# A change to a kernel

A Trainium2 kernel in raw Bass. Each change is traced through the code before it is run; then its result is given, and at the end why.

## The inputs

The reference program's inputs, by name, type and shape:

~~~text
x: float32 [50000, 128]
src: int32 [25000]
dst: int32 [25000]
edge_attr_32: float32 [25000, 32]
edge_attr_64: float32 [25000, 64]
edge_weight: float32 [25000]
L0_gnn_W: float32 [128, 128]
L0_gnn_att_src: float32 [4, 32]
L0_gnn_att_dst: float32 [4, 32]
L0_gnn_bias: float32 [128]
L0_gnn_gamma: float32 [128]
L0_gnn_beta: float32 [128]
L1_gnn_W_in: float32 [128, 128]
L1_gnn_b_in: float32 [128]
L1_gnn_Ws: float32 [3, 128, 128]
L1_gnn_bs: float32 [3, 128]
L2_gnn_Wq: float32 [128, 128]
L2_gnn_bq: float32 [128]
L2_gnn_Wk: float32 [128, 128]
L2_gnn_bk: float32 [128]
L2_gnn_Wv: float32 [128, 128]
L2_gnn_bv: float32 [128]
L2_gnn_We: float32 [32, 8]
L2_gnn_be: float32 [8]
L2_gnn_Wo: float32 [128, 128]
L2_gnn_bo: float32 [128]
L2_gnn_gamma: float32 [128]
L2_gnn_beta: float32 [128]
L3_gnn_Wq: float32 [128, 128]
L3_gnn_Wk: float32 [128, 128]
L3_gnn_Wv: float32 [128, 128]
L3_gnn_We: float32 [64, 128]
L3_gnn_gate: float32 [4]
L3_gnn_bias: float32 [128]
~~~

## The kernel

This version passes the check below. Parts that the changes do not touch are left out, as marked.

~~~python
from contextlib import ExitStack
import concourse.bass as bass
from concourse import mybir
F32 = mybir.dt.float32
I32 = mybir.dt.int32
U32 = mybir.dt.uint32
U8 = mybir.dt.uint8
ALU = mybir.AluOpType
ACT = mybir.ActivationFunctionType
AX = mybir.AxisListType
P = 128
D = 128
SUB = 4
CH = P * SUB
NODES, EDGES = 50000, 25000
RING = 5
SECT = 32
N_CH = -(-NODES // (2 * CH))
NT = N_CH * 2 * CH
ET = -(-EDGES // (2 * CH)) * 2 * CH
TILES = ET // P
E_CH = ET // CH
G_CH = -(-EDGES // CH)
GT = G_CH * CH
# ... lines 25 to 31 left out
def build(nc, x, src, dst, ea32, ea64, ew, w, out):
    ctx = ExitStack()
    def sb(name, shape, dt=F32):
        return ctx.enter_context(nc.sbuf_tensor(name, shape, dt))
    def dram(name, shape, dt=F32):
        return nc.dram_tensor(name, shape, dt, kind="Internal").ap()
    sems, handles = {}, []
    def S(name):
        if name not in sems:
            if len(sems) == len(handles):
                handles.append(ctx.enter_context(nc.semaphore(f"signal_{len(handles)}")))
            sems[name] = handles[len(sems)]
        return sems[name]
# ... lines 45 to 55 left out
    tables = [dram(f"table_{n}", [NT + rows, D]) for n, rows in (("xw0", ET), ("xw1", GT), ("xw2", GT), ("x2", GT), ("x3", GT))]
# ... lines 57 to 59 left out
    nst_row = dram("nst_row", [1, ET])
    nxt_row = dram("nxt_row", [1, ET])
    cnt_row, own_row = dram("cnt_row", [1, ET]), dram("own_row", [1, ET])
    z8, a8 = dram("z8", [8, ET]), dram("a8", [8, ET])
# ... lines 64 to 69 stand in the diff
    W0 = sb("W0", [P, D])
    WI0 = sb("WI0", [P, D])
    WS = [None, sb("WS1", [P, D]), sb("WS2", [P, D])]
# ... lines 73 to 85 left out
    q3_cols = sb("q3_cols", [P, 4])
# ... lines 87 to 95 left out
    ps = ctx.enter_context(nc.psum_tensor("ps", [P, 8, CH], F32))
# ... lines 97 to 100 left out
    def by_row(cols, width=D):
        return cols[:, :, None].to_broadcast([P, cols.shape[1], width])
    with ExitStack() as tmp:
        def tb(name, shape, dt=F32):
            return tmp.enter_context(nc.sbuf_tensor(name, shape, dt))
# ... lines 106 to 111 left out
        sums = tb("sums", [P, 6, 4])
# ... lines 113 to 121 left out
 (bs0c, w["L1_gnn_bs"][0]), (h2_bias, w["L1_gnn_bs"][1]),
                (bq, w["L2_gnn_bq"]), (bk, w["L2_gnn_bk"]), (bv, w["L2_gnn_bv"])]
        rows = [(bias0, w["L0_gnn_bias"]), (gamma0, w["L0_gnn_gamma"]), (beta0, w["L0_gnn_beta"]),
# ... lines 125 to 227 left out
                    V.tensor_reduce(sums[:, k, :], t.rearrange("p (h c) -> p h c", h=4), AX.X, ALU.add).then_inc(S("sums"), 1)
                V.tensor_reduce(We3s[0:64, :], We3[:].rearrange("p (h c) -> p h c", h=4), AX.X, ALU.add).then_inc(S("sums"), 1)
# ... lines 230 to 247 left out
    def ln_plan(n, stats, root, scale, apply):
        return {n + ".stats": (stats, f"{n}_st"), n + ".root": (root, n + "_sd"),
                n + ".scale": (scale, f"{n}_rs {n}_nm"), n + ".apply": (apply, n + "_out")}
# ... lines 251 to 265 left out
    def ln_apply(act, c, n, L, b, to, t):
        c.due(act, n + "_nm", L)
        for j in range(SUB):
            last = nc.scalar.activation(to[:, j * D:(j + 1) * D], t[:, j * D:(j + 1) * D], ACT.Identity,
# ... lines 270 to 273 left out
        def _(L, i=0):
            ln_root(act, step, n, L, B[L % len(B)])
        @step(n + ".apply")
        def _(L, i=0):
            ln_apply(act, step, n, L, B[L % len(B)], B[L % len(B)][to], B[L % len(B)][of])
    def ln_vector(v, step, B, n, of, ready):
        @step(n + ".stats")
        def _(L, i=0):
            ln_stats(v, step, n, L, B[L % len(B)], B[L % len(B)][of], ready)
        @step(n + ".scale")
        def _(L, i=0):
            ln_scale(v, step, n, L, B[L % len(B)])
    def row_pair(t, k):
        return t[:, 2 * k * D:(2 * k + 2) * D].rearrange("p (r f) -> p f r", r=2)
    def turn(pe, to, t, width=P):
        for j in range(SUB):
            last = nc.tensor.transpose(to[0:width, j * P:(j + 1) * P], t[:, j * width:(j + 1) * width], ident[:])
        return last
# ... lines 292 to 300 left out
        for n, width in (("st", 3 * SUB), ("sd", SUB), ("rs", SUB), ("nm", SUB)):
# ... lines 302 to 310 left out
    with ExitStack() as tmp:
# ... lines 312 to 314 left out
        xsT, xdT = ring("xsT", 2, (P, CH)), ring("xdT", 2, (P, CH))
# ... lines 316 to 326 left out
        T_XT, T_H, T_G, T_A, T_B, T_C, T_D = ps[:, 0, :], ps[:, 1, :], (ps[:, 2, :], ps[:, 3, :]), ps[:, 4, :], ps[:, 5, :], ps[:, 6, :], ps[:, 7, :]
# ... lines 328 to 333 left out
        def landed(eng, name, slots, c):
            eng.wait_ge(S(f"{name}{c % slots}"), 16 * (c // slots + 1))
# ... lines 336 to 421 left out
                    nc.tensor.matmul(T_H[0:8, :], att_dst[:], xdT[k % 2][:], start=False, stop=True).then_inc(S("z_ps"), 1)
# ... lines 423 to 705 left out
                b["M"] = stack.enter_context(nc.sbuf_tensor(f"M_{tag}_{k}", [P, CH + 1], F32))
                b["dn"] = stack.enter_context(nc.sbuf_tensor(f"dn_{tag}_{k}", [P, 32], F32))
                b["rd"] = stack.enter_context(nc.sbuf_tensor(f"rd_{tag}_{k}", [P, 32], F32))
# ... lines 709 to 724 left out
        def due(self, eng, name, L, back=0, each=1):
            if L >= back:
                eng.wait_ge(S(name), (L - back + 1) * each)
        def due_dma(self, eng, name, L, back=0):
            if L >= back:
                eng.wait_ge(S(f"{name}{(L - back) % RING}"), 16 * ((L - back) // RING + 1))
        def issue(self, name, L):
            if name not in self.names:
                self.names.append(name)
            return S(f"{name}{L % RING}")
# ... lines 735 to 738 left out
        def rows(self, table, L, base=NT):
            return table[base + L * CH:base + (L + 1) * CH, :].rearrange("(j p) f -> p j f", p=P)
        def cols(self, row, L, parts=P):
# ... lines 742 to 762 left out
        V = nc.vector
        b, before = hop.B[L % len(hop.B)], hop.before(L)
# ... lines 765 to 767 left out
        V.tensor_copy(b["M"][:, 0:1], before["M"][:, CH:CH + 1]).then_inc(S("M_first"), 1)
        step.due(v, "M_first", L)
        V.tensor_tensor_scan(b["M"][:, 1:CH + 1], b["pen"][:], limit, b["M"][:, 0:1], ALU.min, ALU.max).then_inc(S("M"), 1)
        step.due(v, "M", L)
        V.tensor_tensor(b["p"][:], score, b["M"][:, 1:CH + 1], ALU.subtract).then_inc(S("dz"), 1)
        V.tensor_tensor(b["F"][:], b["pen"][:], b["M"][:, 0:CH], ALU.min).then_inc(S("Dm0"), 1)
        step.due(v, "Dm0", L)
        V.tensor_tensor(b["F"][:], b["F"][:], b["M"][:, 1:CH + 1], ALU.subtract).then_inc(S("Dm"), 1)
# ... lines 776 to 781 left out
        V = nc.vector
        b, before = hop.B[L % len(hop.B)], hop.before(L)
        step.due(v, "p", L)
        step.due(v, ready, L)
        V.scalar_tensor_tensor(out=b["msg"][:], in0=value, scalar=bias, in1=b["p"][:],
                               op0=ALU.add, op1=ALU.mult).then_inc(S("msg"), 1)
        step.due(v, "F", L)
        step.due(v, "den", L, 1)
        V.tensor_tensor_scan(b["den"][:], b["F"][:], b["p"][:], before["den"][:, CH - 1:CH], ALU.mult, ALU.add).then_inc(S("den"), 1)
        step.due(v, "msg", L)
        step.due(v, "num", L, 1)
        V.tensor_tensor_scan(b["num"][:], b["F"][:], b["msg"][:], before["num"][:, CH - 1:CH], ALU.mult, ALU.add).then_inc(S("num"), 1)
# ... lines 794 to 798 left out
        V = nc.vector
        n = SUB * heads
        step.due(v, "den_rows", L)
        V.tensor_scalar(b["dn"][:, 0:n], den_r[:, 0:n], eps_den, None, ALU.add).then_inc(S("dn"), 1)
# ... lines 803 to 810 left out
    K = [ps[:, k, :] for k in range(8)]
    segments = ExitStack()
    same_seg = segments.enter_context(nc.sbuf_tensor("same_seg", [P, ET], U8))
    deg4, root4, dis4, inv4 = (segments.enter_context(nc.sbuf_tensor(n, [P, TILES], F32)) for n in ("deg4", "root4", "dis4", "inv4"))
    new_phase()
    with ExitStack() as tmp:
        W = ET // SECT
        def tile(name, width=W, parts=P):
# ... lines 819 to 857 left out
            def _(pool):
                nc.gpsimd.iota(number[:], pattern=[[1, W]], base=NT, channel_multiplier=W).then_inc(S("number"), 1)
# ... lines 860 to 886 left out
            def _(act):
                act.wait_ge(S("dz"), 1)
                nc.scalar.activation(z[:], z[:], ACT.Exp).then_inc(S("p"), 1)
                act.wait_ge(S("dzs"), 1)
                nc.scalar.activation(zs[:], zs[:], ACT.Exp).then_inc(S("p_self"), 1)
                act.wait_ge(S("deg4_in"), 16)
                nc.scalar.activation(root4[:], deg4[:], ACT.Sqrt, bias=1.0).then_inc(S("root4"), 1)
# ... lines 894 to 951 left out
                V.scalar_tensor_tensor(out=top[:], in0=penQ[:], scalar=carry[2][:, 0:1], in1=top[:], op0=ALU.min, op1=ALU.max).then_inc(S("maximum"), 1)
                v.wait_ge(S("maximum"), 1)
                V.tensor_tensor(z[:], z[:], top[:], ALU.subtract).then_inc(S("dz"), 1)
# ... lines 955 to 982 left out
                V.scalar_tensor_tensor(out=top[:], in0=top[:], scalar=1e-16, in1=zs[:], op0=ALU.add, op1=ALU.add).then_inc(S("den"), 1)
# ... lines 984 to 996 left out
    with ExitStack() as tmp:
# ... lines 998 to 1001 left out
        xsT, xdT, a_b, as_b, nst = (ring(n, 2) for n in ("xsT", "xdT", "a_b", "as_b", "nst"))
        xd, x1_b, num, t_b, xw_b = ring("xd", 3), ring("x1_b", 3), ring("num", 2), ring("t_b", 2), ring("xw_b", 3)
# ... lines 1004 to 1011 left out
        T_X, T_W = ps[:, 6, :], ps[:, 7, :]
# ... lines 1013 to 1018 left out
        def landed(eng, name, slots, c):
            eng.wait_ge(S(f"{name}{c % slots}"), 16 * (c // slots + 1))
# ... lines 1021 to 1026 left out
        with nc.Block() as block:
# ... lines 1028 to 1062 left out
            def _(pool):
                def read_map(t):
                    if t >= 4:
                        pool.wait_ge(pool_dma[f"map_read{t % 4}"], 16 * (t // 4))
                    pool.indirect_dma_start(out=slot_idx[:, t:t + 1], out_offset=None, in_=node_map,
                                            in_offset=bass.IndirectOffsetOnAxis(ap=src_idx[:, t:t + 1], axis=0),
                                            bounds_check=NT - 1, oob_is_err=False).then_inc(pool_dma[f"map_read{t % 4}"], 16)
                for t in range(TILES):
                    read_map(t)
                for k in range(4):
                    pool.wait_ge(pool_dma[f"map_read{k}"], 16 * len(range(k, TILES, 4)))
            @block.tensor
            def _(pe):
# ... lines 1076 to 1092 left out
                def xw_rows(c, h):
# ... lines 1094 to 1096 left out
                    for j in range(SUB):
                        last = nc.tensor.matmul(T_W[:, j * D:(j + 1) * D], x1T[h][:, j * P:(j + 1) * P], WI0[:],
# ... lines 1099 to 1101 left out
                for t in range(-1, N_P + 3):
# ... lines 1103 to 1115 left out
                    for h in range(2):
                        if live(t):
# ... lines 1118 to 1121 left out
                            for j in range(SUB):
                                last = nc.tensor.transpose(T_G[h][:, j * P:(j + 1) * P], cols[:, j, :], ident[:])
# ... lines 1124 to 1127 left out
            def _(act):
                def scaled_rows(c, h):
# ... lines 1130 to 1132 left out
                    for j in range(SUB):
                        k = (2 * c + h) * SUB + j
                        last = nc.scalar.activation(blocks(xw_b[c % 3])(4 * h + j), blocks(T_W)(j), ACT.Copy, scale=dis4[:, k:k + 1])
                    last.then_inc(S("xw"), 1)
                for t in range(N_P + 4):
# ... lines 1138 to 1155 left out
                    for h in range(2):
                        if live(t - 1):
# ... lines 1158 to 1160 left out
                            for k in range(4):
                                last = nc.scalar.activation(blocks(n_b)(4 * h + k), blocks(T_G[h])(k), ACT.Identity,
# ... lines 1163 to 1166 left out
                    for h in range(2):
                        if live(t - 2):
# ... lines 1169 to 1172 left out
                            for k in range(4 * h, 4 * h + 4):
                                last = nc.scalar.activation(blocks(x1_b[q % 3])(k), blocks(t_b[q % 2])(k), ACT.Identity,
# ... lines 1175 to 1179 left out
            def _(v):
# ... lines 1181 to 1192 left out
                def residual(q, h):
# ... lines 1194 to 1213 left out
                            V.tensor_tensor(half(a_b[t % 2], h), T_S[h], half(a_b[t % 2], h), ALU.mult).then_inc(S("msg"), 1)
# ... lines 1215 to 1220 left out
                        V.tensor_tensor_scan(num[t % 2][:], nst[t % 2][:], a_b[t % 2][:], num[(t - 1) % 2][:, W2 - 1:W2], ALU.mult, ALU.add).then_inc(S("num"), 1)
# ... lines 1222 to 1281 left out
    for layer in range(3):
        last_layer = layer == 2
        new_phase()
        with ExitStack() as tmp:
            def ring(name, n, width=CH):
                return [tmp.enter_context(nc.sbuf_tensor(f"{name}_g{layer}_{k}", [P, width], F32)) for k in range(n)]
# ... lines 1288 to 1291 left out
            T_X, T_O, T_W = (ps[:, 0, :], ps[:, 1, :]), (ps[:, 2, :], ps[:, 3, :]), (ps[:, 4, :], ps[:, 5, :])
            def live(c):
                return 0 <= c < G_CH
# ... lines 1295 to 1300 stand in the diff
                return (layer * ((N_CH + 1) // 2)) + k
            def edge_rows(table, c, base=NT):
                return table[base + c * CH:base + (c + 1) * CH, :].rearrange("(p j) f -> p (j f)", p=P)
            def landed(eng, name, slots, c):
                eng.wait_ge(S(f"{name}{c % slots}"), 16 * (c // slots + 1))
            def gather_count(c):
                return 16 * SUB * (layer * len(range(c % 6, G_CH, 6)) + c // 6 + 1)
# ... lines 1308 to 1314 stand in the diff
                            sp.dma_start(own[t % 4][:], edge_rows(tables[layer], t)).then_inc(S(f"own_in{t % 4}"), 16)
                        if last_layer and live(t):
# ... lines 1317 to 1320 left out
                        if k is not None:
                            if k >= 5:
                                landed(sp, "y_out", 5, k - 5)
                            sp.dma_start(y[k % 5][:], wide(tables[4], of_all(k))).then_inc(S(f"y_in{k % 5}"), 16)
                        k = node_chunk(t - 8)
# ... lines 1326 to 1331 stand in the diff
                            of = x2_e if last_layer else xw
                            sp.dma_start(edge_rows(tables[layer + 1], c), of[c % 3][:]).then_inc(S(f"stored{c % 3}"), 16)
                    for c in range(G_CH - 3, G_CH):
# ... lines 1335 to 1340 stand in the diff
                        if c >= 6:
                            pool.wait_ge(S("xsT_ps"), c - 5)
                        for j in range(SUB):
                            k = c * SUB + j
                            pool.indirect_dma_start(out=gs[c % 6][:, j * D:(j + 1) * D], out_offset=None, in_=tables[layer],
                                                    in_offset=bass.IndirectOffsetOnAxis(ap=slot_idx[:, k:k + 1], axis=0),
                                                    bounds_check=NT + GT - 1, oob_is_err=False).then_inc(pool_dma[f"gcn{c % 6}"], 16)
# ... lines 1348 to 1350 left out
                def _(pe):
                    for t in range(G_CH + 3):
                        if live(t):
# ... lines 1354 to 1356 left out
                            turn(pe, T_X[t % 2], gs[t % 6]).then_inc(S("xsT_ps"), 1)
                            pe.wait_ge(S("own_bias"), SUB * (t + 1))
# ... lines 1359 to 1364 stand in the diff
                            if last_layer:
                                if c >= 2:
                                    pe.wait_ge(S("v"), c - 1)
                                turn(pe, T_W[c % 2], hT[c % 3]).then_inc(S("h_ps"), 1)
                            else:
                                if c >= 2:
                                    pe.wait_ge(S("xw"), c - 1)
                                rows_times(pe, T_W[c % 2], hT[c % 3], WS[layer + 1]).then_inc(S("xw_ps"), 1)
                @block.scalar
                def _(act):
                    for t in range(G_CH + 8):
# ... lines 1376 to 1382 left out
                        if live(c) and not last_layer:
                            act.wait_ge(S("xw_ps"), c + 1)
                            if c >= 3:
                                landed(act, "stored", 3, c - 3)
                            for j in range(SUB):
                                k = c * SUB + j
# ... lines 1389 to 1394 stand in the diff
                            squares = y_st[k % 3].rearrange("p (j t) -> p j t", t=3)[:, :, 2]
                            nc.scalar.activation(y_sd[k % 3][:], squares, ACT.Sqrt, bias=eps[:, 0:1], scale=1.0 / D).then_inc(S("y_sd"), 1)
                        k = node_chunk(t - 6)
                        if k is not None:
                            act.wait_ge(S("y_nm"), k + 1)
                            for j in range(2 * SUB):
                                blk = y[k % 5][:, j * D:(j + 1) * D]
                                last = nc.scalar.activation(blk, blk, ACT.Identity, scale=y_rs[k % 3][:, j:j + 1], bias=y_nm[k % 3][:, j:j + 1])
                            last.then_inc(S("y"), 1)
# ... lines 1404 to 1409 left out
                        if live(c) and last_layer:
# ... lines 1411 to 1413 left out
                            for j in range(SUB):
                                last = nc.scalar.activation(x2_e[c % 3][:, j * D:(j + 1) * D], v_b[c % 3][:, j * D:(j + 1) * D], ACT.Identity,
# ... lines 1416 to 1418 left out
                def _(v):
# ... lines 1420 to 1422 left out
                    for t in range(G_CH + 7):
# ... lines 1424 to 1470 left out
                        if live(q) and last_layer:
# ... lines 1472 to 1475 left out
                            for j in range(SUB):
                                k = q * SUB + j
                                last = V.scalar_tensor_tensor(out=v_b[q % 3][:, j * D:(j + 1) * D], in0=T_W[q % 2][:, j * D:(j + 1) * D], scalar=dis4[:, k:k + 1],
                                                              in1=x1_e[q % 8][:, j * D:(j + 1) * D], op0=ALU.mult, op1=ALU.add)
                            last.then_inc(S("v"), 1)
                        q = t - 5
                        if live(q) and last_layer:
                            v.wait_ge(S("rs"), q + 1)
                            mean = st[q % 3].rearrange("p (j t) -> p j t", t=3)[:, :, 1]
                            V.scalar_tensor_tensor(out=nm[q % 3][:], in0=mean, scalar=-1.0, in1=rs[q % 3][:],
# ... lines 1486 to 1510 stand in the diff
                **ln_plan("f", 474, 490, 516, 522), "scatter": (540, "")}
        new_phase()
        with ExitStack() as tmp:
            hop = Line(tmp, f"t{kind}", plan, lag, "xsT pen kb qk p F den num msg xo " + ("xdT w" if kind == 2 else "own u x4"),
# ... lines 1515 to 1529 stand in the diff
                q_rows = tmp.enter_context(nc.sbuf_tensor("q_rows", [1, P + 1], F32))
                def sections(rows):
                    return rows.rearrange("h (s e) -> (h s) e", s=SECT)
            with nc.Block() as block:
# ... lines 1534 to 1547 stand in the diff
                        sp.wait_ge(S("q_edges"), 16)
                    @step("load")
                    def _(L):
                        b = B[L % RING]
                        if kind == 2:
# ... lines 1553 to 1559 stand in the diff
                            sp.dma_start(b["eaT"][65:69, :], q_edges[:, L * CH:(L + 1) * CH]).then_inc(step.issue("q_in", L), 16)
                            sp.dma_start(rows4(b["own"][:]), hop.rows(table, L)).then_inc(step.issue("own_in", L), 16)
                    if kind == 2:
                        @step("store")
# ... lines 1564 to 1571 stand in the diff
                    @step("gather")
                    def _(L):
                        for name in ["xsT_ps"] + ["xdT_ps", "xo", "x2b"] * (kind == 2):
                            step.due(pool, name, L, RING)
                        hop.gather(pool, L)
                    if kind == 3:
                        @step("scatter")
                        def _(L):
                            step.due(pool, "f_out", L)
                            for t in range(SUB):
                                k = L * SUB + t
                                pool.indirect_dma_start(out=out, out_offset=bass.IndirectOffsetOnAxis(ap=end_idx[:, k:k + 1], axis=0),
                                                        in_=B[L % RING]["x4"][:, t * D:(t + 1) * D], in_offset=None,
                                                        bounds_check=NODES - 1, oob_is_err=False).then_inc(pool_dma[f"scattered{L % RING}"], 16)
# ... lines 1586 to 1590 left out
                @block.tensor
                def _(pe):
                    step = hop.steps()
# ... lines 1594 to 1601 stand in the diff
                        nc.tensor.transpose(K[4][0:1, 0:P], q_sum[:, 0:1], ident[:]).then_inc(S("q_first"), 1)
                        pe.wait_ge(S("q_rows"), 1)
                        nc.tensor.transpose(K[5][:, 0:1], q_rows[:, 1:P + 1], ident[0:1, 0:1]).then_inc(S("q_last"), 1)
# ... lines 1605 to 1621 stand in the diff
                        step.due(pe, "xsT", L)
                        if kind == 2:
                            step.due(pe, "xdT", L)
                            nc.tensor.matmul(K[0], Wk[:], b["xsT"][:], start=True, stop=True).then_inc(S("k_ps"), 1)
                            nc.tensor.matmul(K[1], Wq[:], b["xdT"][:], start=True, stop=True).then_inc(S("q_ps"), 1)
# ... lines 1627 to 1633 stand in the diff
                    @step("values")
                    def _(L):
                        step.due(pe, "msg", L, 1)
                        nc.tensor.matmul(K[3], (Wv if kind == 2 else Wv3)[:], B[L % RING]["xsT"][:], start=True, stop=True).then_inc(S("v_ps"), 1)
                    if kind == 2:
# ... lines 1639 to 1645 stand in the diff
                            b = B[L % RING]
                            step.due(pe, "qk", L)
                            nc.tensor.matmul(K[2], head_sum[:], b["qk"][:], start=False, stop=True).then_inc(S("z_ps"), 1)
                        @step("turn_rd")
                        def _(L):
                            step.due(pe, "rd_wide", L)
                            step.due(pe, "oT", L, 1)
                            turn(pe, K[4], B[L % RING]["rd_wide"]).then_inc(S("rdT_ps"), 1)
                        @step("rows_o")
                        def _(L):
                            step.due(pe, "oT", L)
                            step.due(pe, "h_res", L, 1)
                            rows_times(pe, K[7], B[L % RING]["xsT"], Wo).then_inc(S("wo_ps"), 1)
# ... lines 1659 to 1679 stand in the diff
                            step.due(pe, "divided", L, 1)
# ... lines 1681 to 1691 stand in the diff
                    @step("copy_xT")
                    def _(L):
                        b = B[L % RING]
                        step.due(act, "xsT_ps", L)
                        nc.scalar.copy(b["xsT"][:], K[0]).then_inc(S("xsT"), 1)
                        if kind == 2:
                            step.due(act, "xdT_ps", L)
# ... lines 1699 to 1706 stand in the diff
                        if kind == 2:
                            step.due(act, "k_ps", L)
                            nc.scalar.activation(b["kb"][:], K[0], ACT.Identity, bias=bk[:, 0:1]).then_inc(S("kb"), 1)
                        else:
                            step.due(act, "z_ps", L)
                            nc.scalar.mul(b["kb"][:], K[1], float(32.0 ** -0.5)).then_inc(S("kb"), 1)
                    @step("exps")
                    def _(L):
                        run_weights(act, step, B[L % RING], L)
                    if kind == 2:
                        @step("widen_rd")
                        def _(L):
                            b = B[L % RING]
                            step.due(act, "rd", L)
                            step.due(act, "qk", L)
                            nc.scalar.copy(b["rd_wide"].rearrange("p (n c) -> p n c", c=D // heads), by_row(b["rd"][:], D // heads)).then_inc(S("rd_wide"), 1)
                        @step("copy_q")
# ... lines 1724 to 1729 stand in the diff
                        @step("f.root")
                        def _(L):
                            ln_root(act, step, "f", L, B[L % RING])
                        @step("f.apply")
                        def _(L):
                            if L >= RING:
                                act.wait_ge(pool_dma[f"scattered{L % RING}"], 16 * SUB * (L // RING))
                            ln_apply(act, step, "f", L, B[L % RING], B[L % RING]["x4"], B[L % RING]["u"])
                    step.run()
                @block.vector
                def _(v):
                    V = nc.vector
                    step = hop.steps()
# ... lines 1743 to 1756 stand in the diff
                        V.tensor_scalar(q_sum[:], qn[:], -1.0, 1.0, ALU.mult, ALU.add).then_inc(S("q_end"), 1)
                        v.wait_ge(S("q_end"), 1)
                        v.wait_ge(S("q_slots_in"), 16)
                        V.tensor_tensor(qe[:], qe[:], q_sum[:], ALU.mult).then_inc(S("q_ends"), 1)
                        v.wait_ge(S("q_suf_ps"), 1)
                        V.tensor_copy(q_suf_row[:], K[3][0:1, 0:P]).then_inc(S("q_suf_row"), 1)
                        v.wait_ge(S("q_ends"), 1)
                        V.tensor_tensor_scan(back(q_sum), back(qn), back(qe), 0.0, ALU.mult, ALU.add).then_inc(S("q_bwd"), 1)
                        v.wait_ge(S("q_none"), 1)
                        v.wait_ge(S("q_suf_row"), 1)
                        v.wait_ge(S("q_first"), 1)
                        V.tensor_tensor_scan(back(q_rows[:, 0:P]), back(q_suf_row), back(K[4][0:1, 0:P]), 0.0, ALU.mult, ALU.add).then_inc(S("q_rows"), 1)
# ... lines 1769 to 1774 left out
                    def _(L):
                        b = B[L % RING]
                        step.due(v, "kb", L)
                        if kind == 2:
                            step.due(v, "q_ps", L)
                            V.scalar_tensor_tensor(out=b["qk"][:], in0=K[1], scalar=bq[:, 0:1], in1=b["kb"][:],
                                                   op0=ALU.add, op1=ALU.mult).then_inc(S("qk"), 1)
                        else:
                            V.scalar_tensor_tensor(out=b["qk"][:], in0=b["kb"][:], scalar=0.2, in1=b["kb"][:],
                                                   op0=ALU.mult, op1=ALU.max).then_inc(S("zl"), 1)
                    @step("maximum")
                    def _(L):
                        score = K[2] if kind == 2 else B[L % RING]["qk"][:]
                        run_maximum(v, step, hop, L, score, score, "z_ps" if kind == 2 else "zl")
# ... lines 1789 to 1802 stand in the diff
                            step.due(v, "rdT_ps", L)
                            step.due(v, "num", L)
                            V.tensor_tensor(b["xsT"][:], K[4], b["num"][:], ALU.mult).then_inc(S("oT"), 1)
                    else:
                        @step("divide")
                        def _(L):
                            b = B[L % RING]
                            divisor(v, step, b, L, K[5], heads, 1e-16)
                            divide(v, step, b, L, K[4], heads, b["o"])
                    if kind == 2:
                        @step("residual")
                        def _(L):
                            b = B[L % RING]
                            hop.due_gathered(v, L)
                            V.tensor_tensor(rows4(b["xo"][:]), rows4(b["own"][:]), each_row(bo), ALU.add).then_inc(S("xo"), 1)
                            V.tensor_tensor(rows4(b["w"][:]), rows4(b["own"][:]), each_row(beta2), ALU.add).then_inc(S("x2b"), 1)
                        @step("h_res")
                        def _(L):
                            b = B[L % RING]
                            step.due(v, "wo_ps", L)
                            step.due(v, "xo", L)
                            V.tensor_tensor(b["u"][:], K[7], b["xo"][:], ALU.add).then_inc(S("h_res"), 1)
                        ln_vector(v, step, B, "d", "u", "h_res")
                        @step("x3_pre")
                        def _(L):
                            b = B[L % RING]
                            step.due(v, "d_out", L)
                            V.tensor_tensor(rows4(b["v"][:]), rows4(b["v"][:]), each_row(gamma2), ALU.mult).then_inc(S("dg"), 1)
                            step.due(v, "dg", L)
                            step.due(v, "x2b", L)
                            V.tensor_tensor(b["u"][:], b["v"][:], b["w"][:], ALU.add).then_inc(S("x3_pre"), 1)
                        ln_vector(v, step, B, "e", "u", "x3_pre")
                    else:
                        @step("residual")
                        def _(L):
                            b = B[L % RING]
                            step.due_dma(v, "own_in", L)
                            V.tensor_tensor(rows4(b["xo"][:]), rows4(b["own"][:]), each_row(bias3), ALU.add).then_inc(S("xo"), 1)
                        @step("x4_pre")
                        def _(L):
                            b = B[L % RING]
                            step.due(v, "divided", L)
                            step.due(v, "xo", L)
# ... lines 1846 to 1855 stand in the diff
    import numpy as np
    from concourse import bacc
# ... lines 1858 to 1873 left out
        return nc.dram_tensor(name, list(a.shape), mybir.dt.from_np(a.dtype), kind="ExternalInput").ap()
# ... lines 1875 to 1880 left out
~~~

## The check

Each version is built for the chip and then run in the instruction-level simulator with its race detector on. The run must end, and the outputs must be finite and agree with the reference within bounds. A version can fail by a data race, a semaphore race, a deadlock, NaN or inf, wrong values, a read of memory that it has not written, or a refusal by the build. The simulator fills memory that was never written with NaN and refuses most reads of bytes that still belong to an earlier tile.

## Change 1, to the kernel above

~~~diff
--- before.py
+++ after.py
@@ -64,6 +64,7 @@
     xsT_d, xdT_d = dram("xsT_d", [P, ET]), dram("xdT_d", [P, ET])
     xd_rows = dram("xd_rows", [ET, D])
     q_slots, q_edges = dram("q_slots", [4, ET]), dram("q_edges", [4, ET])
+    eaT_d = dram("eaT_d", [96, ET])
     ident = sb("ident", [P, P])
     ones = sb("ones", [1, P])
     eps = sb("eps", [P, 1])
@@ -1295,6 +1296,15 @@
             y = [tmp.enter_context(nc.sbuf_tensor(f"y_g{layer}_{k}", [P, 2 * CH], F32)) for k in range(5)]
             y_st, y_sd, y_rs, y_nm = (ring(n, 3, k) for n, k in (("y_st", 24), ("y_sd", 8), ("y_rs", 8), ("y_nm", 8)))
             N_Y = (N_CH + 1 - layer) // 2 if layer < 2 else 0
+            ea_in = [tmp.enter_context(nc.sbuf_tensor(f"ea_in_g{layer}_{k}", [P, SUB, 96], F32)) for k in range(3)]
+            ea_t = [tmp.enter_context(nc.sbuf_tensor(f"ea_t_g{layer}_{k}", [96, CH], F32)) for k in range(2)]
+            T_E = ps[:, 6, :], ps[:, 7, :]
+            N_E = len(range(layer, G_CH, 3))
+            def ea_chunk(t):
+                return t // 3 if t % 3 == 1 and 0 <= t // 3 < N_E else None
+            def ea_rows(attr, k):
+                c = 3 * k + layer
+                return attr[c * CH:(c + 1) * CH, :].rearrange("(p j) f -> p j f", p=P)
             def node_chunk(t):
                 return t // 2 if t % 2 == 0 and 0 <= t // 2 < N_Y else None
             def of_all(k):
@@ -1308,7 +1318,7 @@
             with nc.Block() as block:
                 @block.sync
                 def _(sp):
-                    for t in range(G_CH + 8):
+                    for t in range(G_CH + 9):
                         if live(t):
                             if t >= 4:
                                 sp.wait_ge(S("own_ps"), t - 3)
@@ -1326,6 +1336,17 @@
                         if k is not None:
                             sp.wait_ge(S("y"), k + 1)
                             sp.dma_start(wide(out, of_all(k)), y[k % 5][:]).then_inc(S(f"y_out{k % 5}"), 16)
+                        k = ea_chunk(t)
+                        if k is not None:
+                            if k >= 3:
+                                sp.wait_ge(S("ea_ps"), k - 2)
+                            sp.dma_start(ea_in[k % 3][:, :, 0:32], ea_rows(ea32, k)).then_inc(S(f"ea_in{k % 3}"), 16)
+                            sp.dma_start(ea_in[k % 3][:, :, 32:96], ea_rows(ea64, k)).then_inc(S(f"ea_in{k % 3}"), 16)
+                        k = ea_chunk(t - 5)
+                        if k is not None:
+                            c = 3 * k + layer
+                            sp.wait_ge(S("ea_t"), k + 1)
+                            sp.dma_start(eaT_d[:, c * CH:(c + 1) * CH], ea_t[k % 2][:]).then_inc(S(f"ea_out{k % 2}"), 16)
                         c = t - (7 if last_layer else 4)
                         if live(c):
                             sp.wait_ge(S("x2" if last_layer else "xw"), c + 1)
@@ -1335,6 +1356,8 @@
                         landed(sp, "stored", 3, c)
                     for k in range(max(0, N_Y - 5), N_Y):
                         landed(sp, "y_out", 5, k)
+                    for k in range(N_E - 2, N_E):
+                        landed(sp, "ea_out", 2, k)
                 @block.gpsimd
                 def _(pool):
                     for c in range(G_CH):
@@ -1359,6 +1382,14 @@
                             if t >= 2:
                                 pe.wait_ge(S("with_self"), t - 1)
                             turn(pe, T_O[t % 2], own[t % 4]).then_inc(S("own_ps"), 1)
+                        k = ea_chunk(t - 2)
+                        if k is not None:
+                            pe.wait_ge(S(f"ea_in{k % 3}"), 32 * (k // 3 + 1))
+                            if k >= 2:
+                                pe.wait_ge(S("ea_t"), k - 1)
+                            for j in range(SUB):
+                                last = nc.tensor.transpose(T_E[k % 2][0:96, j * P:(j + 1) * P], ea_in[k % 3][:, j, :], ident[:])
+                            last.then_inc(S("ea_ps"), 1)
                         c = t - 2
                         if live(c):
                             pe.wait_ge(S("hT"), c + 1)
@@ -1389,6 +1420,13 @@
                                 last = nc.scalar.activation(xw[c % 3][:, j * D:(j + 1) * D], T_W[c % 2][:, j * D:(j + 1) * D], ACT.Copy,
                                                             scale=inv4[:, k:k + 1])
                             last.then_inc(S("xw"), 1)
+                        k = ea_chunk(t - 3)
+                        if k is not None:
+                            act.wait_ge(S("ea_ps"), k + 1)
+                            if k >= 2:
+                                landed(act, "ea_out", 2, k - 2)
+                            nc.scalar.copy(ea_t[k % 2].rearrange("f (p j) -> f j p", j=SUB),
+                                           T_E[k % 2][0:96, :].rearrange("f (j p) -> f j p", j=SUB)).then_inc(S("ea_t"), 1)
                         k = node_chunk(t - 4)
                         if k is not None:
                             act.wait_ge(S("y_st"), 4 * (k + 1))
@@ -1486,25 +1524,25 @@
                                                    op0=ALU.mult, op1=ALU.mult).then_inc(S("nm"), 1)
             all_meet()
     segments.close()
-    q_all = ctx.enter_context(nc.sbuf_tensor("q_all", [P, 4, 2 * P], F32))
     for kind in (2, 3):
         heads = 8 if kind == 2 else 4
         width = 32 if kind == 2 else 64
-        table, ea = tables[kind + 1], (ea32 if kind == 2 else ea64)
+        table, turned = tables[kind + 1], (eaT_d[0:32, :] if kind == 2 else eaT_d[32:96, :])
         if kind == 2:
             lag, plan = HOP4_LAG, {
-                "load": (1, "ea_in pen_in"), "residual": (130, "xo x2b"),
-                "turn_x": (20, "xsT_ps xdT_ps eaT_ps"), "copy_xT": (30, "xsT xdT eaT"), "products": (62, "k_ps q_ps"),
-                "values": (101, "v_ps"), "copy_z": (75, "kb"), "qk": (120, "qk"), "scores": (129, "z_ps"),
-                "maximum": (149, "M_first M dz Dm0 Dm"), "gather": (-420, ""), "exps": (181, "p F"),
-                "sums": (232, "msg den num"), "scores_e": (103, ""), "turn_sums": (242, "den_rows"), "divisor": (254, "dn rd"),
-                "widen_rd": (256, "rd_wide"), "turn_rd": (272, "rdT_ps"), "divide": (318, "oT"), "rows_o": (322, "wo_ps"), "h_res": (350, "h_res"),
-                **ln_plan("d", 356, 360, 388, 390), "x3_pre": (464, "dg x3_pre"), **ln_plan("e", 476, 499, 527, 534),
-                "store": (565, "stored"), "turn_q": (574, "x3T_ps"), "copy_q": (602, "x3T")}
+                "load": (1, "ea_in pen_in"), "residual": (129, "xo x2b"),
+                "turn_x": (-37, "xsT_ps xdT_ps"), "copy_xT": (62, "xsT xdT"), "products": (78, "k_ps q_ps"),
+                "values": (173, "v_ps"), "copy_z": (73, "kb"), "qk": (118, "qk"), "scores": (81, "z_ps"),
+                "maximum": (157, "M_first M dz Dm0 Dm"), "gather": (-420, ""), "exps": (172, "p F"),
+                "sums": (192, "msg den num"), "scores_e": (54, ""), "turn_sums": (218, "den_rows"), "divisor": (276, "dn rd"),
+                "widen_rd": (264, "rd_wide"), "turn_rd": (260, "rdT_ps"), "divide": (303, "oT"), "rows_o": (339, "wo_ps"), "h_res": (330, "h_res"),
+                **ln_plan("d", 400, 358, 425, 437), "x3_pre": (437, "dg x3_pre"), **ln_plan("e", 467, 483, 502, 509),
+                "store": (565, "stored"), "turn_q": (581, "x3T_ps"), "copy_q": (632, "x3T"),
+                "query": (648, "q3_ps"), "keep_q": (649, "q_kept"), "store_q": (655, "q_out")}
         else:
             lag, plan = HOP5_LAG, {
                 "load": (1, "ea_in pen_in ew_in q_in own_in"),
-                "turn_x": (72, "xsT_ps eaT_ps"), "copy_xT": (100, "xsT eaT"), "residual": (105, "xo"), "products": (136, "z_ps"),
+                "turn_x": (72, "xsT_ps"), "copy_xT": (100, "xsT"), "residual": (105, "xo"), "products": (136, "z_ps"),
                 "gather": (-420, ""), "values": (163, "v_ps"), "copy_z": (174, "kb"), "qk": (218, "zl"),
                 "maximum": (227, "M_first M dz Dm0 Dm"), "exps": (261, "p F"), "sums": (286, "msg den num"),
                 "turn_sums": (342, "den_rows"), "divide": (403, "dn rd divided"), "x4_pre": (416, "x4_pre"),
@@ -1515,15 +1553,16 @@
                       {"gs": (table, NT + GT, slot_idx), **({"own": (table, NT + GT, own_idx)} if kind == 2 else {})})
             B = hop.B
             for L, b in enumerate(B):
-                b["ea"] = tmp.enter_context(nc.sbuf_tensor(f"ea_{kind}_{L}", [P, SUB * width], F32))
                 b["eaT"] = tmp.enter_context(nc.sbuf_tensor(f"eaT_{kind}_{L}", [width + (1 if kind == 2 else 5), CH], F32))
                 if kind == 2:
                     b["rd_wide"], b["u"], b["v"], b["xn"] = b["kb"], b["F"], b["p"], b["msg"]
+                    b["q"] = tmp.enter_context(nc.sbuf_tensor(f"q_{L}", [4, CH], F32))
                 else:
                     b["o"] = b["kb"]
+            if kind == 2:
+                q_pad = tmp.enter_context(nc.sbuf_tensor("q_pad", [4, ET - GT], F32))
             if kind == 3:
                 SW = ET // SECT
-                q_turned = tmp.enter_context(nc.sbuf_tensor("q_turned", [P, 8, P], F32))
                 qn, qe, q_sum, q_suf = (tmp.enter_context(nc.sbuf_tensor(n, [P, SW], F32)) for n in ("qn", "qe", "q_sum", "q_suf"))
                 q_carry = tmp.enter_context(nc.sbuf_tensor("q_carry", [P, 1], F32))
                 q_suf_row = tmp.enter_context(nc.sbuf_tensor("q_suf_row", [1, P], F32))
@@ -1534,14 +1573,12 @@
                 @block.sync
                 def _(sp):
                     step = hop.steps()
+                    if kind == 2:
+                        sp.wait_ge(S("q_none"), 1)
+                        sp.dma_start(q_slots[:, GT:ET], q_pad[:]).then_inc(S("q_padded"), 16)
                     if kind == 3:
                         for h in range(4):
                             sp.dma_start(qn[h * SECT:(h + 1) * SECT, :], sections(nxt_row)).then_inc(S("next_in"), 16)
-                        sp.wait_ge(S("q_turned"), 2)
-                        for h in range(4):
-                            sp.dma_start(q_slots[h, 0:P * P].rearrange("(r p) -> r p", p=P), q_turned[:, 2 * h, :]).then_inc(S("q_slots"), 16)
-                            sp.dma_start(q_slots[h, P * P:ET].rearrange("(r p) -> r p", p=P), q_turned[0:TILES - P, 2 * h + 1, :]).then_inc(S("q_slots"), 16)
-                        sp.wait_ge(S("q_slots"), 128)
                         sp.dma_start(qe[:], sections(q_slots)).then_inc(S("q_slots_in"), 16)
                         sp.wait_ge(S("q_fix"), 1)
                         sp.dma_start(sections(q_edges), q_sum[:]).then_inc(S("q_edges"), 16)
@@ -1553,7 +1590,7 @@
                             step.due_dma(sp, "stored", L, RING)
                         else:
                             step.due(sp, "f_out", L, RING)
-                        sp.dma_start(b["ea"].rearrange("p (j f) -> p j f", j=SUB), hop.rows(ea, L, 0)).then_inc(step.issue("ea_in", L), 16)
+                        sp.dma_start(b["eaT"][0:width, :], turned[:, L * CH:(L + 1) * CH]).then_inc(step.issue("ea_in", L), 16)
                         sp.dma_start(b["pen"][:], hop.cols(pen_row, L)).then_inc(step.issue("pen_in", L), 16)
                         if kind == 3:
                             sp.dma_start(b["eaT"][64:65, :], hop.cols(ew, L, 1)).then_inc(step.issue("ew_in", L), 16)
@@ -1564,8 +1601,14 @@
                         def _(L):
                             step.due(sp, "e_out", L)
                             sp.dma_start(hop.rows(tables[4], L), rows4(B[L % RING]["xn"][:])).then_inc(step.issue("stored", L), 16)
+                        @step("store_q")
+                        def _(L):
+                            step.due(sp, "q_kept", L)
+                            sp.dma_start(q_slots[:, L * CH:(L + 1) * CH], B[L % RING]["q"][:]).then_inc(step.issue("q_out", L), 16)
                     step.run()
                     step.end_dmas(sp)
+                    if kind == 2:
+                        sp.wait_ge(S("q_padded"), 16)
                 @block.gpsimd
                 def _(pool):
                     step = hop.steps()
@@ -1594,8 +1637,6 @@
                     if kind == 2:
                         pe.wait_ge(S("be_row"), RING)
                     else:
-                        for k in range(8):
-                            nc.tensor.transpose(K[6 + k // 4][:, k % 4 * P:(k % 4 + 1) * P], q_all[:, k // 2, k % 2 * P:(k % 2 + 1) * P], ident[:]).then_inc(S("q_turned_ps"), 1)
                         pe.wait_ge(S("q_suf"), 1)
                         nc.tensor.transpose(K[3][0:1, 0:P], q_suf[:, 0:1], ident[:]).then_inc(S("q_suf_ps"), 1)
                         pe.wait_ge(S("q_bwd"), 1)
@@ -1605,17 +1646,12 @@
                     @step("turn_x")
                     def _(L):
                         b = B[L % RING]
-                        step.due_dma(pe, "ea_in", L)
                         step.due(pe, "kb" if kind == 2 else "xsT", L, 1)
                         hop.due_gathered(pe, L)
                         turn(pe, K[0], b["gs"]).then_inc(S("xsT_ps"), 1)
                         if kind == 2:
                             step.due(pe, "qk", L, 1)
                             turn(pe, K[1], b["own"]).then_inc(S("xdT_ps"), 1)
-                        step.due(pe, "M" if kind == 2 else "eaT", L, 1)
-                        if kind == 2:
-                            step.due(pe, "dz", L, 1)
-                        turn(pe, K[2], b["ea"], width).then_inc(S("eaT_ps"), 1)
                     @step("products")
                     def _(L):
                         b = B[L % RING]
@@ -1627,7 +1663,7 @@
                         else:
                             step.due(pe, "kb", L, 1)
                             nc.tensor.matmul(K[1], k3_rep[:], b["xsT"][:], start=True, stop=False)
-                            step.due(pe, "eaT", L)
+                            step.due_dma(pe, "ea_in", L)
                             step.due_dma(pe, "ew_in", L)
                             step.due_dma(pe, "q_in", L)
                             nc.tensor.matmul(K[1], we3_rep[:], b["eaT"][:], start=False, stop=True).then_inc(S("z_ps"), 1)
@@ -1639,7 +1675,9 @@
                         @step("scores_e")
                         def _(L):
                             b = B[L % RING]
-                            step.due(pe, "eaT", L)
+                            step.due_dma(pe, "ea_in", L)
+                            step.due(pe, "M", L, 1)
+                            step.due(pe, "dz", L, 1)
                             nc.tensor.matmul(K[2], we2_rep[:], b["eaT"][:], start=True, stop=False)
                         @step("scores")
                         def _(L):
@@ -1659,21 +1697,17 @@
                         @step("turn_q")
                         def _(L):
                             step.due(pe, "e_out", L)
-                            step.due(pe, "x3T", L, 1)
+                            step.due(pe, "q_kept", L, 1)
                             turn(pe, K[6], B[L % RING]["xn"]).then_inc(S("x3T_ps"), 1)
-                        def query_cols(L):
+                        @step("query")
+                        def _(L):
                             step.due(pe, "x3T", L)
-                            for j in range(SUB):
-                                last = nc.tensor.matmul(K[5][:, 32 + 4 * j:36 + 4 * j], B[L % RING]["xdT"][:, j * P:(j + 1) * P], q3_cols[:], start=True, stop=True)
-                            return last
+                            nc.tensor.matmul(K[6][0:4, :], q3_cols[:], B[L % RING]["xdT"][:], start=True, stop=True).then_inc(S("q3_ps"), 1)
                     @step("turn_sums")
                     def _(L):
                         b = B[L % RING]
                         if kind == 2:
                             step.due(pe, "rd", L, 1)
-                            step.due(pe, "q_kept", L, 4)
-                            if L >= 3:
-                                query_cols(L - 3)
                             step.due(pe, "den", L)
                         else:
                             step.due(pe, "num", L)
@@ -1681,11 +1715,6 @@
                             turn(pe, K[4], b["num"])
                         den_rows(pe, K[5], b["den"], sel8 if kind == 2 else sel4, heads).then_inc(S("den_rows"), 1)
                     step.run()
-                    if kind == 2:
-                        pe.wait_ge(S("rd"), G_CH)
-                        for L in range(G_CH - 3, G_CH):
-                            step.due(pe, "q_kept", L, 1)
-                            query_cols(L).then_inc(S("last_cols"), 1)
                 @block.scalar
                 def _(act):
                     step = hop.steps()
@@ -1699,8 +1728,6 @@
                             if L >= RING:
                                 act.wait_ge(S("q_kept"), L - RING + 1)
                             nc.scalar.copy(b["xdT"][:], K[1]).then_inc(S("xdT"), 1)
-                        step.due(act, "eaT_ps", L)
-                        nc.scalar.copy(b["eaT"][0:width, :], K[2][0:width, :]).then_inc(S("eaT"), 1)
                     @step("copy_z")
                     def _(L):
                         b = B[L % RING]
@@ -1724,6 +1751,11 @@
                         def _(L):
                             step.due(act, "x3T_ps", L)
                             nc.scalar.copy(B[L % RING]["xdT"][:], K[6]).then_inc(S("x3T"), 1)
+                        @step("keep_q")
+                        def _(L):
+                            step.due(act, "q3_ps", L)
+                            step.due_dma(act, "q_out", L, RING)
+                            nc.scalar.copy(B[L % RING]["q"][:], K[6][0:4, :]).then_inc(S("q_kept"), 1)
                         ln_act(act, step, B, "d", "v", "u")
                         ln_act(act, step, B, "e", "xn", "u")
                     else:
@@ -1743,14 +1775,10 @@
                     if kind == 2:
                         for b in B:
                             V.memset(b["eaT"][width:width + 1, :], 1.0).then_inc(S("be_row"), 1)
-                        V.memset(q_all[:], 0.0).then_inc(S("q_none"), 1)
-                        v.wait_ge(S("q_none"), 1)
+                        V.memset(q_pad[:], 0.0).then_inc(S("q_none"), 1)
                     else:
                         def back(t):
                             return t[:, ::-1]
-                        for k in range(2):
-                            v.wait_ge(S("q_turned_ps"), 4 * k + 4)
-                            V.tensor_copy(q_turned[:, 4 * k:4 * k + 4, :], K[6 + k].rearrange("p (k f) -> p k f", k=4)).then_inc(S("q_turned"), 1)
                         V.memset(q_rows[:], 0.0).then_inc(S("q_none"), 1)
                         v.wait_ge(S("next_in"), 64)
                         V.tensor_tensor_scan(back(q_suf), back(qn), back(qn), 1.0, ALU.mult, ALU.mult).then_inc(S("q_suf"), 1)
@@ -1789,14 +1817,10 @@
                     @step("sums")
                     def _(L):
                         run_sums(v, step, hop, L, K[3], bv[:, 0:1] if kind == 2 else 0.0, "v_ps")
-                    def keep_query(L):
-                        V.tensor_copy(q_all[:, :, SUB * L:SUB * L + SUB], K[5][:, 32:48].rearrange("p (j h) -> p h j", h=4)).then_inc(S("q_kept"), 1)
                     if kind == 2:
                         @step("divisor")
                         def _(L):
                             divisor(v, step, B[L % RING], L, K[5], heads, 1e-8)
-                            if L >= 3:
-                                keep_query(L - 3)
                         @step("divide")
                         def _(L):
                             b = B[L % RING]
@@ -1846,10 +1870,6 @@
                             V.tensor_tensor(b["u"][:], b["o"][:], b["xo"][:], ALU.add).then_inc(S("x4_pre"), 1)
                         ln_vector(v, step, B, "f", "u", "x4_pre")
                     step.run()
-                    if kind == 2:
-                        for L in range(G_CH - 3, G_CH):
-                            v.wait_ge(S("last_cols"), L - G_CH + 4)
-                            keep_query(L)
             all_meet()
     ctx.close()
 def kernel(**inputs):
~~~

### Trace

1. Hunks in order.
- `eaT_d`: DRAM [96, ET], new.
- Layer loop setup: `ea_in` x3 [P,4,96], `ea_t` x2 [96,CH], `T_E` = banks 6 and 7, `ea_chunk`, `ea_rows`.
- Layer sync: G_CH+9 trips; loads on `ea_in0..2`, stores on `ea_out0..1`, end waits.
- Layer PE: four transposes into `T_E`, `ea_ps`. Layer ACT: permuting copy, `ea_t`.
- Hop plan: `q_all` gone, `turned` replaces `ea`, kind 2 offsets retuned, steps `query`, `keep_q`, `store_q`.
- Hop buffers: `ea`, `q_turned` gone; `q` x5 and `q_pad` added.
- Hop sync: `q_pad` to `q_slots`; turned-table writes of kind 3 removed; `eaT` loaded directly; `store_q`.
- Hop PE: `q_all` transposes, `eaT` turn in K[2] and `query_cols` removed; `query` into K[6][0:4]; `scores_e` gains waits.
- Hop ACT: `eaT` copy removed, `keep_q` added. Hop vector: `q_pad` memset; `q_turned` copies and `keep_query` removed.

2. Sizes: N_CH=49, NT=50176, ET=25600, G_CH=49, GT=25088, ET-GT=512. Does every chunk get turned? `N_E = len(range(layer, G_CH, 3))` gives 17, 16, 16, and `c = 3*k+layer` covers 0..48, ending at row 25088, the same extent the old `hop.rows(ea, L, 0)` read. `ea_chunk(t)` fires at t=3k+1, last t=49. Sync stores at t=54 of 0..57, PE works at t=51 of 0..51, ACT at t=52 of 0..56. No trip is cut off.

3. Layer counts. Load k=3 waits `ea_ps` >= 1, so chunk 0 is transposed before slot 0 is rewritten. Two DMAs share a semaphore; PE waits `32*(k//3+1)`: k=0 32, k=8 96, k=16 192. A partial total cannot satisfy it, since the slot's next pair is issued only after PE consumed the earlier pair. PE at k=2 waits `ea_t` >= 1, freeing bank 6. ACT at k=2 waits `ea_out0` >= 16 before rewriting `ea_t[0]`. The store waits `ea_t` >= k+1. The tail awaits the last two stores; earlier ones were awaited by ACT, and `all_meet()` follows. Each new name has one producer.

4. Could the new waits close a cycle? Chunk k loads at trip 3k+1, PE turns it at 3k+3, ACT copies at 3k+4, sync stores at 3k+6. Slot reuse looks back to PE trip 3k-6, ACT trip 3k-2 and sync trip 3k. Every new edge points to an earlier trip of the other engine, so the printed order holds no cycle.

5. Does the permutation come out right? `ea_rows` puts edge 4p+j on partition p, slice j. The transpose gives T_E[f, j*128+p]; the copy writes `"f (p j) -> f j p"`, so column 4p+j holds edge 4p+j. The hop loads natural columns, rows 0:32 for ea32 and 32:96 for ea64, matching the two loads. A 128x96 fp32 input gives a 96x512 output of 2048 bytes, one bank. ACT may read PSUM and write SBUF. The printed tuples put the other layer outputs in banks 0..5; unprinted uses of 6 and 7 are not visible.

6. Space: the layer phase grows by 3x1536+2x2048 = 8704 bytes per partition. Kind 2 changes by +10240 +2048 -2560 -4096 = +5632. Kind 3 shrinks. The totals cannot be formed.

7. `eaT` in the hops. Row 32 is memset by VectorE while the DMA writes rows 0:32, disjoint; PE waits `be_row`. Load L waits `stored` of L-5, which follows e_out and so z_ps of L-5; the PE completes matmuls in order, so `scores_e` has read the slot. K[2] is rewritten after `M` and `dz` of L-1, its two readers. In kind 3, load follows f_out of L-5, and `products` waits `ea_in`, `ew_in`, `q_in`.

8. The query path. `turn_q` waits q_kept(L-1), `copy_q` reads K[6], `query` waits x3T(L) and overwrites K[6][0:4], `keep_q` waits q3_ps. `start=True` clears the bank's bits in the quadrant and overwrites, as the Trainium skill's PSUM page gives for a `first_mm` matmul. Stationary [P,4] against moving [P,512] yields [4,512] in edge order. `xdT` is rewritten in `copy_xT` only after q_kept(L-5). `q` waits q_out(L-5). Columns 25088..25599 come from zeroed `q_pad` after `q_none`. `end_dmas` and `q_padded` precede `all_meet()`, so kind 3 reads a complete `q_slots`. Removed `q_turned`, `last_cols` and `eaT` waits have no printed survivor.

9. Does the retuned plan deadlock? Assume steps are issued in order of L*lag + offset; HOP4_LAG is unprinted. `turn_x` (-37) waits kb(L-1), hence `products` at 78-lag: lag above 115. `copy_xT` (62) waits q_kept(L-5) on its own engine, 649-5*lag: lag at least 118. The pair with `h_res` (330) ahead of `rows_o` (339) is odd: VectorE h_res(L) precedes qk(L+2) if 2*lag > 212, while PE rows_o(L) follows scores(L+2) if 2*lag < 258. Since scores needs qk and h_res needs rows_o, a lag of 107..128 is a cycle.

10. What does the passing plan say of the lag? Its `load` at 1 waits `stored` (565) of L-5 on the same queue: lag at least 113. That does not exclude 113..128. If offsets are time slots, the old VectorE steps modulo 136 fall as maximum 13, divide 46, x3_pre 56, e.stats 68, h_res 78, d.stats 84, sums 96, scales and divisor 116..119, qk 120, residual 130: an even packing. Near 118 sums and h_res both land at 114. A lag near 136 is the likelier reading, not a proof.

11. Trial of the new plan at 136, chunk n in slot n. VectorE: divisor(n-2) 4, d.scale(n-3) 17, maximum(n-1) 21, x3_pre(n-3) 29, divide(n-2) 31, sums(n-1) 56, h_res(n-2) 58, e.stats(n-3) 59, e.scale(n-3) 94, qk(n) 118, d.stats(n-2) 128, residual(n) 129. PE: values(n-1) and turn_q(n-4) 37, scores_e(n) 54, rows_o(n-2) 67, products 78, scores 81, turn_sums(n-1) 82, turn_x(n+1) 99, query(n-4) 104, turn_rd(n-1) 124. ACT: d.apply(n-3) 29, exps(n-1) 36, copy_xT 62, copy_z 73, e.root(n-3) 75, d.root(n-2) 86, copy_q(n-4) 88, e.apply(n-3) 101, keep_q(n-4) 105, widen_rd(n-1) 128. h_res(n-2) needs rows_o(n-2), behind scores_e(n), which needs maximum(n-1), already past. qk needs copy_z and products, both reachable; scores then proceeds; d.root waits d.stats, after qk. keep_q follows query; widen_rd waits the next slot's divisor, which needs turn_sums(n-1), reachable. No cycle.

12. Aliases under the new order: rewriting `xsT` by `copy_xT`(L+5) needs turn_x(L+5), after rows_o(L) on PE at any admissible lag (-37+5*lag > 339). `msg`(L+5) follows v_ps(L+5), behind turn_q(L), and the new load is behind stored(L). `F` is guarded by ea_in(L+5), after e_out(L). These close.

13. Weighing: data, counts and ordering close on printed lines. The one live fault is the h_res/rows_o cycle for a lag of 128 or less; step 10 points above that. The riskiest new access is the shared K[6] query, closed by `step.due(pe, "q_kept", L, 1)` and `step.due(pe, "x3T", L)`. A pass is forecast, with deadlock as the main alternative.

Verdict before the run: it passes the check (chance of passing: 77 in 100).

### Result

The version passed the check.

## Why change 1 passed

A near version produced NaN or inf:

~~~text
NonfiniteError: q_slots has 2048 nan elements, 2%
~~~

From that version to this one:

~~~diff
--- before.py
+++ after.py
@@ -1560,4 +1560,6 @@
                 else:
                     b["o"] = b["kb"]
+            if kind == 2:
+                q_pad = tmp.enter_context(nc.sbuf_tensor("q_pad", [4, ET - GT], F32))
             if kind == 3:
                 SW = ET // SECT
@@ -1572,4 +1574,7 @@
                 def _(sp):
                     step = hop.steps()
+                    if kind == 2:
+                        sp.wait_ge(S("q_none"), 1)
+                        sp.dma_start(q_slots[:, GT:ET], q_pad[:]).then_inc(S("q_padded"), 16)
                     if kind == 3:
                         for h in range(4):
@@ -1603,4 +1608,6 @@
                     step.run()
                     step.end_dmas(sp)
+                    if kind == 2:
+                        sp.wait_ge(S("q_padded"), 16)
                 @block.gpsimd
                 def _(pool):
@@ -1769,4 +1776,5 @@
                         for b in B:
                             V.memset(b["eaT"][width:width + 1, :], 1.0).then_inc(S("be_row"), 1)
+                        V.memset(q_pad[:], 0.0).then_inc(S("q_none"), 1)
                     else:
                         def back(t):
~~~

Compute steps cover only the G_CH = 49 live chunks. `store_q` therefore writes `q_slots` columns 0 to GT = 25088, while the table is [4, ET] with ET = 25600. Phase 3 reads all of it through `sp.dma_start(qe[:], sections(q_slots))`. Before the change the tail came from `q_all`, which a memset had cleared whole and whose transposes reached column ET. The change removes that path, so the last 512 columns need a writer of their own.

The near version lacked one. Its message counts 2048 NaN elements, which is 4 rows of 512, and 2048 of 102400 is the printed 2%. The missing lines are the `q_pad` tile, `V.memset(q_pad[:], 0.0).then_inc(S("q_none"), 1)` and `sp.dma_start(q_slots[:, GT:ET], q_pad[:])`. Here `sp.wait_ge(S("q_none"), 1)` orders the memset before the DMA, and the closing `sp.wait_ge(S("q_padded"), 16)` stands ahead of `all_meet()`.

The rule comes from the check's text: memory never written holds NaN. That the full 16 means all data has landed is what the Trainium skill's DMA page states.

On a chip. No chip run of this version is shown, and a pass in the simulator leaves that open.

The trace in hindsight. The forecast was right. Step 8 decided it: "Columns 25088..25599 come from zeroed `q_pad` after `q_none`", with both end waits named. Step 13 calls the K[6] query riskiest; the run that failed points to the pad.

Step 5 is false in "A 128x96 fp32 input gives a 96x512 output": each transpose gives 96x128, and the four of the `for j in range(SUB)` loop fill 96x512, 2048 bytes.

The recounted values of steps 2 to 4, 6 and 9 to 12 hold. Steps 9 to 11 rest on the unprinted HOP4_LAG and on an assumed issue order. The pass settles that this build does not deadlock; it does not give the lag. The bank 6 and 7 uses left out and the space totals are settled for this build only.

To carry over. When a table written whole is changed to be written chunk by chunk over the live chunks, compare the columns written with the columns its next reader loads, and find a writer and an awaited semaphore for the padded tail.
